# A change to a kernel

A Trainium2 kernel in raw Bass. Each change is traced through the code before it is run; then its result is given, and at the end why.

## The inputs

From the reference program:

~~~python
kernel_name = 'mk_adj_resnorm_d1_adj_r2_959adb'
_drawn_inputs = setup_inputs
def setup_inputs(seed: int=0):
    np.random.seed(seed)
    _w = jnp.asarray
    def _rec_inputs():
        import jax
        import jax.numpy as jnp
        _gk = jax.random.key(seed)
        x = -0.0002928 + 1 * jax.random.normal(jax.random.fold_in(_gk, 1), (8, 1024, 128), jnp.float32)
        _a = jax.random.bernoulli(jax.random.fold_in(_gk, 2), 0.015625, (8, 1024, 1024))
        adj = _a.astype(jnp.int32)
        return (x, adj)
    x, adj = _rec_inputs()
    def _L0_gnn_setup():
        import jax, jax.numpy as jnp
        import numpy as np
        LEAKY_SLOPE = 0.2
        NEG_INF = -9000000000000000.0
        def _edge_scores(h, a_k):
            e = jnp.einsum('bid,bjd->bij', h * a_k[:, 0], h)
            return jax.nn.leaky_relu(e, negative_slope=LEAKY_SLOPE)
        key = jax.random.key(seed)
        k1, k2, k3, k4, k5, k6 = jax.random.split(key, 6)
        B, N, D = (32, 256, 128)
        hidden = jax.random.normal(k1, (B, N, D), dtype=jnp.float32)
        adj = jax.random.randint(k2, (B, N, N), 0, 5, dtype=jnp.int32)
        a_0 = jax.random.normal(k3, (D, 1), dtype=jnp.float32)
        a_1 = jax.random.normal(k4, (D, 1), dtype=jnp.float32)
        a_2 = jax.random.normal(k5, (D, 1), dtype=jnp.float32)
        a_3 = jax.random.normal(k6, (D, 1), dtype=jnp.float32)
        return {'hidden': hidden, 'adj': adj, 'a_0': a_0, 'a_1': a_1, 'a_2': a_2, 'a_3': a_3}
    _L0_gnn_all = _L0_gnn_setup()
    _L0_gnn_in = {k: v for k, v in _L0_gnn_all.items() if k in ('a_0', 'a_1', 'a_2', 'a_3')}
    del _L0_gnn_all
    return {'x': x, 'adj': adj, 'L0_gnn_a_0': _L0_gnn_in['a_0'], 'L0_gnn_a_1': _L0_gnn_in['a_1'], 'L0_gnn_a_2': _L0_gnn_in['a_2'], 'L0_gnn_a_3': _L0_gnn_in['a_3']}
def setup_inputs(seed=0):
    import zlib
    import numpy as np
    out = dict(_drawn_inputs(seed))
    spreads = {}
    factors = {}
    for name, (base, spread) in spreads.items():
        noise = np.random.default_rng([zlib.crc32(name.encode()), seed]).standard_normal(out[name].shape)
        drawn = base * np.exp(spread * noise) if base else spread * noise
        out[name] = jnp.asarray(drawn.astype(out[name].dtype))
    for name, factor in factors.items():
        out[name] = (out[name] * factor).astype(out[name].dtype)
    return out
~~~

## The kernel

This version passes the check below.

~~~python
import concourse.bass as bass
from concourse import mybir
from contextlib import ExitStack
F32 = mybir.dt.float32
F16 = mybir.dt.float16
BF16 = mybir.dt.bfloat16
I32 = mybir.dt.int32
ALU = mybir.AluOpType
ACT = mybir.ActivationFunctionType
AX_X = mybir.AxisListType.X
AX_XY = mybir.AxisListType.XY
P = 128
SLOPE = 0.2
NEG_INF = -9000000000000000.0
EPS = 1e-05
BANK = 512
KINDS = 4
X_SCALE = 2.0 ** 9
AX_SCALE = 2.0 ** 6
A_LIMIT = 8.0
E_SCALE = X_SCALE * AX_SCALE
P_SCALE = 2.0 ** 10
NO_EDGE = 2.0 ** 70
MAX_LIMIT = 1e15
VAR_LIMIT = 1e30
WARM_UP = 7
WARM_GAP = 7
ADJ_SLOTS = 6
MASK_SLOTS = 6
X_SLOTS = 3
ROW_SLOTS = 3
Q = 4
Y_SLOTS = 3 * Q
PREP_FIRST = (0, 2)
PREP = (-1, 2)
PE_MASKED = 0
PLAIN = 3
def gnn_layer(nc, x, adj, a_all, out):
    B, N, D = x.shape
    T = N // P
    xd = x.rearrange("b (t p) d -> b p t d", p=P)
    adjd = adj.rearrange("b (t p) j -> b t p j", p=P)
    outd = out.rearrange("b (t p) d -> b t p d", p=P)
    ctx = ExitStack()
    with ctx:
        def sb(name, shape, dt=F32):
            return ctx.enter_context(nc.sbuf_tensor(name, shape, dt))
        def ps(name, shape, dt=F32):
            return ctx.enter_context(nc.psum_tensor(name, shape, dt))
        def sem(name):
            return ctx.enter_context(nc.semaphore(name))
        ident = sb("ident", [P, P])
        a_cols = sb("a_cols", [P, KINDS])
        g_x = sb("g_x", [P, T, D])
        g_hT = sb("g_hT", [P, N])
        g_ahT = sb("g_ahT", [P, KINDS, P])
        g_adj = sb("g_adj", [P, N], I32)
        g_is_kind = sb("g_is_kind", [P, KINDS, N], I32)
        g_sloped = sb("g_sloped", [P, N])
        g_leaky = sb("g_leaky", [P, N])
        g_scores = sb("g_scores", [P, N])
        g_probs = sb("g_probs", [P, N])
        g_probsT = sb("g_probsT", [P, T, P])
        g_small = sb("g_small", [P, 16])
        g_stats = sb("g_stats", [P, 6])
        g_y = sb("g_y", [P, D])
        g_o = sb("g_o", [P, D])
        ident_zeroed = sem("ident_zeroed")
        ident_ready = sem("ident_ready")
        a_loaded = sem("a_loaded")
        g_x_loaded = sem("g_x_loaded")
        g_adj_loaded = sem("g_adj_loaded")
        g_xT_ready = sem("g_xT_ready")
        g_hT_ready = sem("g_hT_ready")
        g_ahT_ready = sem("g_ahT_ready")
        g_dve_done = sem("g_dve_done")
        g_edges_ready = sem("g_edges_ready")
        g_sloped_ready = sem("g_sloped_ready")
        g_leaky_ready = sem("g_leaky_ready")
        g_selected = sem("g_selected")
        g_negmax_ready = sem("g_negmax_ready")
        g_probs_ready = sem("g_probs_ready")
        g_probsT_ready = sem("g_probsT_ready")
        g_probsT_copied = sem("g_probsT_copied")
        g_out_ready = sem("g_out_ready")
        g_var_ready = sem("g_var_ready")
        g_std_ready = sem("g_std_ready")
        g_o_ready = sem("g_o_ready")
        g_stored = sem("g_stored")
        g_negmax = g_small[:, 0:1]
        g_sum = g_small[:, 1:2]
        g_rsum = g_small[:, 2:3]
        g_meanvar = g_small[:, 3:5]
        g_vareps = g_small[:, 5:6]
        g_std = g_small[:, 6:7]
        g_rstd = g_small[:, 7:8]
        G = B * T
        QUADS = G // Q
        XW = 2 * D + 16
        x_raw = sb("x_raw", [P, X_SLOTS, T, D + 1])
        xs = sb("xs", [P, T, D])
        x_pair = sb("x_pair", [P, 2, T, XW], F16)
        a_0 = sb("a_0", [P, 1])
        a_factor = sb("a_factor", [P, 1])
        warm = sb("warm", [P, BANK], BF16)
        hT = sb("hT", [P, 2, 4, N], F16)
        adj_in = sb("adj_in", [P, ADJ_SLOTS, N], I32)
        mask = sb("mask", [P, MASK_SLOTS, N], BF16)
        ident_bf = sb("ident_bf", [P, P], BF16)
        sloped = sb("sloped", [P, 2, N])
        neg_scores = sb("neg_scores", [P, ROW_SLOTS, N])
        row_min = sb("row_min", [P, G])
        probs = sb("probs", [P, ROW_SLOTS, N])
        pT_hi = sb("pT_hi", [P, 2, N], F16)
        pT_lo = sb("pT_lo", [P, 2, N], F16)
        y = sb("y", [P, Y_SLOTS, D + 4])
        stats = sb("stats", [P, Y_SLOTS, 6])
        mean_var = sb("mean_var", [P, Y_SLOTS, 2])
        eps_part = sb("eps_part", [P, Y_SLOTS])
        std_inv = sb("std_inv", [P, Y_SLOTS])
        neg_mean = sb("neg_mean", [P, Y_SLOTS])
        shift = sb("shift", [P, Y_SLOTS])
        variance = sb("variance", [P, G])
        power = sb("power", [P, Q])
        y_out = sb("y_out", [P, 2, Q, D])
        ones = sb("ones", [P, 1])
        faults = sb("faults", [P, 3 * G + 2])
        fault_count = sb("fault_count", [P, 1])
        fault_flag = sb("fault_flag", [1, 1], I32)
        ps_edge = ps("ps_edge", [P, 2, N])
        ps_trans = ps("ps_trans", [P, T, P])
        ps_out = ps("ps_out", [P, BANK])
        ps_prep = ps("ps_prep", [P, BANK])
        ps_edges = ps_edge[:, 0, :]
        consts_ready = sem("consts_ready")
        ones_ready = sem("ones_ready")
        a_0_loaded = sem("a_0_loaded")
        factor_ready = sem("factor_ready")
        warm_ready = sem("warm_ready")
        first_loaded = [sem(f"first_loaded{k}") for k in range(2)]
        x_loaded = [sem(f"x_loaded{k}") for k in range(X_SLOTS)]
        adj_loaded = [sem(f"adj_loaded{k}") for k in range(ADJ_SLOTS)]
        xs_ready = sem("xs_ready")
        x_high_ready = sem("x_high_ready")
        x_split = sem("x_split")
        pair_landed = [sem(f"pair_landed{k}") for k in range(2)]
        prepT_ready = sem("prepT_ready")
        prep_high_ready = sem("prep_high_ready")
        prep_rest_ready = sem("prep_rest_ready")
        prep_scaled_ready = sem("prep_scaled_ready")
        hT_ready = sem("hT_ready")
        first_adj_loaded = [sem(f"first_adj_loaded{k}") for k in range(2)]
        first_high_ready = sem("first_high_ready")
        first_rest_ready = sem("first_rest_ready")
        first_tile_ready = sem("first_tile_ready")
        mask_ready = sem("mask_ready")
        edges_ready = sem("edges_ready")
        sloped_ready = sem("sloped_ready")
        masked_ready = sem("masked_ready")
        scores_ready = sem("scores_ready")
        probs_ready = sem("probs_ready")
        pT_ready = sem("pT_ready")
        hi_ready = sem("hi_ready")
        lo_ready = sem("lo_ready")
        last_pT_ready = sem("last_pT_ready")
        last_hi_ready = sem("last_hi_ready")
        last_lo_ready = sem("last_lo_ready")
        pv_ready = sem("pv_ready")
        y_ready = sem("y_ready")
        stats_ready = sem("stats_ready")
        moments_ready = sem("moments_ready")
        eps_ready = sem("eps_ready")
        variance_ready = sem("variance_ready")
        std_ready = sem("std_ready")
        neg_mean_ready = sem("neg_mean_ready")
        shift_ready = sem("shift_ready")
        last_out_ready = sem("last_out_ready")
        last_stored = [sem(f"last_stored{k}") for k in range(3)]
        out_ready = sem("out_ready")
        out_stored = [sem(f"out_stored{k}") for k in range(2)]
        faults_step = sem("faults_step")
        faults_ready = sem("faults_ready")
        faults_summed = sem("faults_summed")
        flag_ready = sem("flag_ready")
        block = ctx.enter_context(nc.Block())
        adjg = adj.rearrange("b (t p) j -> (b t) p j", p=P)
        outq = out.rearrange("b (q s p) d -> (b q) p s d", p=P, s=Q)
        def general_sync(sp):
            sp.sem_inc(g_stored, 16)
            with sp.Fori(0, B) as b:
                sp.wait_ge(g_o_ready, b * T + 1)
                sp.dma_start(g_x[:, :, :], xd[bass.ds(b, 1)].rearrange("a p t d -> (a p) t d")).then_inc(g_x_loaded, 16)
                with sp.Fori(0, T) as t:
                    sp.wait_ge(g_ahT_ready, b * T + t + 1)
                    sp.dma_start(g_adj[:, :], adjd[bass.ds(b, 1), bass.ds(t, 1)].rearrange("a c p j -> (a c p) j")).then_inc(g_adj_loaded, 16)
                    sp.wait_ge(g_o_ready, b * T + t + 2)
                    sp.dma_start(outd[bass.ds(b, 1), bass.ds(t, 1)].rearrange("a c p d -> (a c p) d"), g_o[:, :]).then_inc(g_stored, 16)
            sp.wait_ge(g_stored, 16 * B * T + 16)
        def general_tensor(pe):
            pe.sem_inc(g_probsT_ready, 1)
            with pe.Fori(0, B) as b:
                pe.wait_ge(g_x_loaded, b * 16 + 16)
                pe.wait_ge(g_probsT_copied, b * T + 1)
                for t in range(T):
                    last = pe.transpose(ps_trans[:, t, :], g_x[:, t, :], ident[:, :])
                last.then_inc(g_xT_ready, 1)
                pe.wait_ge(g_hT_ready, b + 1)
                pe.nop(nofuse=True)
                with pe.Fori(0, T) as t:
                    pe.wait_ge(g_ahT_ready, b * T + t + 2)
                    for k in range(KINDS):
                        pe.wait_ge(g_leaky_ready, (b * T + t) * KINDS + k + 1)
                        for c in range(0, N, BANK):
                            last = pe.matmul(ps_edges[:, c:c + BANK], g_ahT[:, k, :], g_hT[:, c:c + BANK],
                                             start=True, stop=True)
                        last.then_inc(g_edges_ready, 1)
                    pe.wait_ge(g_probs_ready, b * T + t + 1)
                    for j in range(T):
                        last = pe.transpose(ps_trans[:, j, :], g_probs[:, j * P:(j + 1) * P], ident[:, :])
                    last.then_inc(g_probsT_ready, 1)
                    pe.wait_ge(g_probsT_copied, b * T + t + 2)
                    for j in range(T):
                        last = pe.matmul(ps_out[:, 0:D], g_probsT[:, j, :], g_x[:, j, :],
                                         start=(j == 0), stop=(j == T - 1))
                    last.then_inc(g_out_ready, 1)
        def general_scalar(act):
            with act.Fori(0, B * T) as g:
                for k in range(KINDS):
                    act.wait_ge(g_edges_ready, g * KINDS + k + 1)
                    act.wait_ge(g_leaky_ready, g * KINDS + k + 1)
                    act.activation(g_sloped[:, :], ps_edges[:, :], ACT.Copy, scale=SLOPE).then_inc(g_sloped_ready, 1)
                act.wait_ge(g_negmax_ready, g + 1)
                act.wait_ge(g_probsT_ready, g + 1)
                act.activation(g_probs[:, :], g_scores[:, :], ACT.Exp, bias=g_negmax,
                               accum_out=g_sum).then_inc(g_probs_ready, 1)
                act.wait_ge(g_var_ready, g + 1)
                act.activation(g_std, g_vareps, ACT.Sqrt).then_inc(g_std_ready, 1)
        def general_vector(dve):
            for credited in (g_o_ready, g_ahT_ready, g_leaky_ready, g_probsT_copied):
                dve.sem_inc(credited, 1)
            with dve.Fori(0, B) as b:
                dve.wait_ge(g_xT_ready, b + 1)
                dve.tensor_copy(g_hT[:, :], ps_trans[:, :, :].rearrange("p t d -> p (t d)")).then_inc(g_hT_ready, 1)
                dve.wait_ge(g_hT_ready, b + 1)
                dve.nop(nofuse=True)
                with dve.Fori(0, T) as t:
                    g = b * T + t
                    STEPS = 5
                    dve.wait_ge(g_adj_loaded, g * 16 + 16)
                    dve.memset(g_scores[:, :], NEG_INF)
                    for k in range(KINDS):
                        dve.tensor_scalar(g_ahT[:, k, :], g_hT[:, bass.ds(t * P, P)], a_cols[:, k:k + 1], None, ALU.mult)
                        last = dve.tensor_scalar(g_is_kind[:, k, :], g_adj[:, :], float(k + 1), None, ALU.is_equal)
                    last.then_inc(g_ahT_ready, 1)
                    dve.wait_ge(g_ahT_ready, g + 2)
                    for k in range(KINDS):
                        dve.wait_ge(g_sloped_ready, g * KINDS + k + 1)
                        dve.tensor_tensor(g_leaky[:, :], ps_edges[:, :], g_sloped[:, :], ALU.max).then_inc(g_leaky_ready, 1)
                        dve.wait_ge(g_leaky_ready, g * KINDS + k + 2)
                        dve.nop(nofuse=True)
                        dve.copy_predicated(g_scores[:, :], g_is_kind[:, k, :], g_leaky[:, :]).then_inc(g_selected, 1)
                        dve.wait_ge(g_selected, g * KINDS + k + 1)
                    dve.tensor_reduce(g_negmax, g_scores[:, :], axis=AX_X, op=ALU.max, negate=True).then_inc(g_negmax_ready, 1)
                    dve.wait_ge(g_probsT_ready, g + 2)
                    dve.tensor_copy(g_probsT[:, :, :], ps_trans[:, :, :]).then_inc(g_probsT_copied, 1)
                    dve.reciprocal(g_rsum, g_sum).then_inc(g_dve_done, 1)
                    dve.wait_ge(g_out_ready, g + 1)
                    dve.wait_ge(g_dve_done, g * STEPS + 1)
                    dve.scalar_tensor_tensor(g_y[:, :], ps_out[:, 0:D], g_rsum,
                                             g_x[:, bass.ds(t, 1), :].rearrange("p a d -> p (a d)"),
                                             op0=ALU.mult, op1=ALU.add).then_inc(g_dve_done, 1)
                    dve.wait_ge(g_dve_done, g * STEPS + 2)
                    dve.bn_stats(g_stats[:, :], g_y[:, :]).then_inc(g_dve_done, 1)
                    dve.wait_ge(g_dve_done, g * STEPS + 3)
                    dve.nop(nofuse=True)
                    dve.bn_aggr(g_meanvar, g_stats[:, :]).then_inc(g_dve_done, 1)
                    dve.wait_ge(g_dve_done, g * STEPS + 4)
                    dve.tensor_scalar(g_vareps, g_meanvar[:, 1:2], EPS, None, ALU.add).then_inc(g_var_ready, 1)
                    dve.wait_ge(g_std_ready, g + 1)
                    dve.reciprocal(g_rstd, g_std).then_inc(g_dve_done, 1)
                    dve.wait_ge(g_dve_done, g * STEPS + 5)
                    dve.wait_ge(g_stored, g * 16 + 16)
                    dve.tensor_scalar(g_o[:, :], g_y[:, :], g_meanvar[:, 0:1], g_rstd,
                                      ALU.subtract, ALU.mult).then_inc(g_o_ready, 1)
        def wait_x(eng, b):
            if b == 0:
                for k in range(2):
                    eng.wait_ge(first_loaded[k], 16)
            else:
                eng.wait_ge(x_loaded[b % X_SLOTS], 16 * (b // X_SLOTS + (1 if b % X_SLOTS else 0)))
        def load_adj(sp, g):
            if g >= ADJ_SLOTS:
                sp.wait_ge(mask_ready, g - ADJ_SLOTS + 1)
            s = g % ADJ_SLOTS
            sp.dma_start(adj_in[:, s, :], adjg[g]).then_inc(adj_loaded[s], 16)
        def load_first_half(eng, k):
            h = slice(k * Q, (k + 1) * Q)
            eng.dma_start(x_raw[:, 0, h, 0:D], xd[0, :, h, :]).then_inc(first_loaded[k], 16)
        def load_first_adj(eng, k):
            c = slice(k * BANK, (k + 1) * BANK)
            eng.dma_start(adj_in[:, 0, c], adjg[0][:, c]).then_inc(first_adj_loaded[k], 16)
        def load_x(sp, b):
            if b >= X_SLOTS:
                sp.wait_ge(y_ready, (b - X_SLOTS + 1) * T)
            s = b % X_SLOTS
            sp.dma_start(x_raw[:, s, :, 0:D], xd[b]).then_inc(x_loaded[s], 16)
        def store_out(sp, i):
            sp.wait_ge(out_ready, i + 1)
            sp.dma_start(outq[i], y_out[:, i % 2, :, :]).then_inc(out_stored[i % 2], 16)
        def prep_place(h):
            if h == 1:
                return ps_trans[:, 0:Q, :].rearrange("p t d -> p (t d)")
            return ps_prep[:, :]
        def prepare_transposes(pe, h):
            b, k = h // 2, h % 2
            if b == 0:
                pe.wait_ge(first_loaded[k], 16)
            else:
                wait_x(pe, b)
            if h >= 2:
                pe.wait_ge(hT_ready, h)
            for s in range(Q):
                last = pe.transpose(prep_place(h)[:, s * P:(s + 1) * P], x_raw[:, b % X_SLOTS, Q * k + s, 0:D], ident[:, :])
            last.then_inc(prepT_ready, 1)
        def prep_step(h):
            b, k = h // 2, h % 2
            return T * (b - 1) + (PREP_FIRST[k] if b == 1 else PREP[k])
        def prepare_high(act, h):
            b, half = h // 2, slice(h % 2 * BANK, (h % 2 + 1) * BANK)
            act.wait_ge(prepT_ready, h + 1)
            act.activation(hT[:, b % 2, 0, half], ps_prep[:, :], ACT.Copy, scale=X_SCALE).then_inc(prep_high_ready, 1)
        def prepare_rest(dve, h):
            b, half = h // 2, slice(h % 2 * BANK, (h % 2 + 1) * BANK)
            dve.wait_ge(prep_high_ready, h - 1)
            dve.scalar_tensor_tensor(hT[:, b % 2, 1, half], ps_prep[:, :], X_SCALE, hT[:, b % 2, 0, half],
                                     op0=ALU.mult, op1=ALU.subtract).then_inc(prep_rest_ready, 1)
        def prepare_scaled(act, h):
            b, half = h // 2, slice(h % 2 * BANK, (h % 2 + 1) * BANK)
            act.wait_ge(prep_rest_ready, h - 1)
            act.activation(hT[:, b % 2, 2, half], ps_prep[:, :], ACT.Copy, scale=a_factor[:, 0:1]).then_inc(prep_scaled_ready, 1)
        def prepare_scaled_rest(dve, h):
            b, half = h // 2, slice(h % 2 * BANK, (h % 2 + 1) * BANK)
            dve.wait_ge(prep_scaled_ready, h - 1)
            dve.scalar_tensor_tensor(hT[:, b % 2, 3, half], ps_prep[:, :], a_factor[:, 0:1], hT[:, b % 2, 2, half],
                                     op0=ALU.mult, op1=ALU.subtract).then_inc(hT_ready, 1)
        def first_part(first, end):
            h = first // BANK
            return prep_place(h)[:, first - h * BANK:end - h * BANK]
        def first_high(act, kind, first, end):
            scale = X_SCALE if kind == 0 else a_factor[:, 0:1]
            return act.activation(hT[:, 0, kind, first:end], first_part(first, end), ACT.Copy, scale=scale)
        def first_rest(dve, kind, first, end):
            scale = X_SCALE if kind == 0 else a_factor[:, 0:1]
            return dve.scalar_tensor_tensor(hT[:, 0, kind + 1, first:end], first_part(first, end), scale,
                                            hT[:, 0, kind, first:end], op0=ALU.mult, op1=ALU.subtract)
        def scale_first_x(pool):
            wait_x(pool, 0)
            pool.tensor_scalar(xs[:, :, :], x_raw[:, 0, :, 0:D], X_SCALE, 1.0, ALU.mult, ALU.mult).then_inc(xs_ready, 1)
        def high_first_x(act):
            wait_x(act, 0)
            act.activation(x_pair[:, 0, :, D:2 * D], x_raw[:, 0, :, 0:D], ACT.Copy, scale=X_SCALE).then_inc(x_high_ready, 1)
        def rest_first_x(pool, k):
            half = slice(Q * k, Q * k + Q)
            pool.wait_ge(x_high_ready, 1)
            pool.wait_ge(xs_ready, 1)
            pool.tensor_tensor(x_pair[:, 0, half, 0:D], xs[:, half, :], x_pair[:, 0, half, D:2 * D],
                               ALU.subtract).then_inc(x_split, 1)
        def turn_x(sp, b):
            sp.wait_ge(hT_ready, 2 * b + 2)
            if b >= 2:
                sp.wait_ge(pv_ready, (b - 1) * T)
            for part in range(2):
                sp.dma_start_transpose(x_pair[:, b % 2, :, (1 - part) * D:(2 - part) * D],
                                       hT[:, b % 2, part, :]).then_inc(pair_landed[b % 2], 16)
        def make_first_mask(pool, k):
            c = slice(k * BANK, (k + 1) * BANK)
            pool.wait_ge(first_adj_loaded[k], 16)
            return pool.tensor_scalar(mask[:, 0, c], adj_in[:, 0, c], -1.0, NO_EDGE, ALU.add, ALU.mult)
        def make_mask(pool, g):
            pool.wait_ge(adj_loaded[g % ADJ_SLOTS], 16 * (g // ADJ_SLOTS + (1 if g % ADJ_SLOTS else 0)))
            if g in range(MASK_SLOTS, MASK_SLOTS + PLAIN):
                pool.wait_ge(edges_ready, g - MASK_SLOTS + 1)
            if g >= MASK_SLOTS + PLAIN:
                pool.wait_ge(masked_ready, g - MASK_SLOTS - PLAIN + 1)
            pool.tensor_scalar(mask[:, g % MASK_SLOTS, :], adj_in[:, g % ADJ_SLOTS, :], -1.0, NO_EDGE,
                               ALU.add, ALU.mult).then_inc(mask_ready, 1)
        def masked_on_pe(g):
            return N if g < PLAIN or g == G - 1 else PE_MASKED
        def add_mask(pool, g):
            c = masked_on_pe(g)
            pool.wait_ge(sloped_ready, g + 1)
            pool.wait_ge(mask_ready, g + 1)
            pool.tensor_tensor(sloped[:, g % 2, c:N], sloped[:, g % 2, c:N], mask[:, g % MASK_SLOTS, c:N],
                               ALU.add).then_inc(masked_ready, 1)
        def edges(pe, g):
            b, t = g // T, g % T
            z = ps_edge[:, g % 2, :]
            if g == 0:
                pe.wait_ge(first_tile_ready, 1)
            else:
                pe.wait_ge(hT_ready, 2 * b + 2)
            if g >= 2:
                pe.wait_ge(scores_ready, g - 1)
            rows = slice(t * P, (t + 1) * P)
            covered = masked_on_pe(g)
            def product(kind, m, start, stop):
                for c in range(0, N, BANK):
                    last = pe.matmul(z[:, c:c + BANK], hT[:, b % 2, kind, rows], hT[:, b % 2, m, c:c + BANK],
                                     start=start, stop=stop)
                return last
            def mask_part(stop):
                pe.wait_ge(mask_ready, g + 1)
                for c in range(0, covered, BANK):
                    end = min(c + BANK, covered)
                    last = pe.matmul(z[:, c:end], ident_bf[:, :], mask[:, g % MASK_SLOTS, c:end], start=False, stop=stop)
                return last
            product(2, 0, True, False)
            product(2, 1, False, False)
            if covered == N:
                product(3, 0, False, False)
                last = mask_part(True)
            else:
                last = product(3, 0, False, True)
            last.then_inc(edges_ready, 1)
        def slope(act, g):
            act.wait_ge(edges_ready, g + 1)
            act.activation(sloped[:, g % 2, :], ps_edge[:, g % 2, :], ACT.Relu,
                           scale=(1.0 - SLOPE) / SLOPE).then_inc(sloped_ready, 1)
        def merge(dve, g):
            if masked_on_pe(g) == N:
                dve.wait_ge(sloped_ready, g + 1)
            else:
                dve.wait_ge(masked_ready, g - PLAIN + 1)
            if g >= ROW_SLOTS:
                dve.wait_ge(probs_ready, g - ROW_SLOTS + 1)
            dve.tensor_tensor_reduce(out=neg_scores[:, g % ROW_SLOTS, :], in0=ps_edge[:, g % 2, :], in1=sloped[:, g % 2, :],
                                     scale=-1.0 / E_SCALE, scalar=3.0e38, op0=ALU.add, op1=ALU.min,
                                     accum_out=row_min[:, g:g + 1]).then_inc(scores_ready, 1)
        def exponentials(act, g):
            act.wait_ge(scores_ready, g + 1)
            if g >= ROW_SLOTS:
                act.wait_ge(pT_ready, g - ROW_SLOTS + 1)
            act.activation(probs[:, g % ROW_SLOTS, :], neg_scores[:, g % ROW_SLOTS, :], ACT.Exp, bias=row_min[:, g:g + 1],
                           scale=-1.0).then_inc(probs_ready, 1)
        def transposes(pe, g):
            pe.wait_ge(probs_ready, g + 1)
            if g == 0:
                pe.wait_ge(hT_ready, 2)
            for j in range(T):
                if g >= 1 and j % Q == 0:
                    pe.wait_ge(lo_ready, 2 * (g - 1) + j // Q + 1)
                last = pe.transpose(ps_trans[:, j, :], probs[:, g % ROW_SLOTS, j * P:(j + 1) * P], ident[:, :])
            last.then_inc(pT_ready, 1)
        def split_high(act, g):
            act.wait_ge(pT_ready, g + 1)
            if g >= 2:
                act.wait_ge(pv_ready, g - 1)
            act.activation(pT_hi[:, g % 2, :], ps_trans[:, :, :].rearrange("p t d -> p (t d)"), ACT.Copy,
                           scale=P_SCALE).then_inc(hi_ready, 1)
        def split_rest(dve, g):
            dve.wait_ge(hi_ready, g + 1)
            for k in range(2):
                half = slice(k * BANK, (k + 1) * BANK)
                dve.scalar_tensor_tensor(pT_lo[:, g % 2, half],
                                         ps_trans[:, k * Q:(k + 1) * Q, :].rearrange("p t d -> p (t d)"), P_SCALE,
                                         pT_hi[:, g % 2, half], op0=ALU.mult, op1=ALU.subtract).then_inc(lo_ready, 1)
        def last_transposes(pe, g):
            pe.wait_ge(probs_ready, g + 1)
            pe.wait_ge(scores_ready, g + 1)
            for k in range(2):
                for j in range(k * Q, (k + 1) * Q):
                    last = pe.transpose(ps_edge[:, g % 2, j * P:(j + 1) * P], probs[:, g % ROW_SLOTS, j * P:(j + 1) * P],
                                        ident[:, :])
                last.then_inc(last_pT_ready, 1)
        def last_high(act, g, k):
            half = slice(k * BANK, (k + 1) * BANK)
            act.wait_ge(last_pT_ready, 2 * (g - G + 2) + k + 1)
            act.wait_ge(pv_ready, g - 1)
            act.activation(pT_hi[:, g % 2, half], ps_edge[:, g % 2, half], ACT.Copy, scale=P_SCALE).then_inc(last_hi_ready, 1)
        def last_rest(dve, g, k):
            half = slice(k * BANK, (k + 1) * BANK)
            dve.wait_ge(last_hi_ready, 2 * (g - G + 2) + k + 1)
            dve.scalar_tensor_tensor(pT_lo[:, g % 2, half], ps_edge[:, g % 2, half], P_SCALE, pT_hi[:, g % 2, half],
                                     op0=ALU.mult, op1=ALU.subtract).then_inc(last_lo_ready, 1)
        def gather_place(g):
            return ps_prep if g in (G - 3, G - 1) else ps_out
        def gather(pe, g):
            b = g // T
            if g % T == 0:
                if b == 0:
                    pe.wait_ge(x_split, 2)
                else:
                    pe.wait_ge(pair_landed[b % 2], 32 * ((b + 1) // 2))
            place = gather_place(g)
            if g < G - 2:
                pe.wait_ge(lo_ready, 2 * g + 2)
            if g >= G - 2:
                pe.wait_ge(y_ready, g - 1)
            elif g >= 1 and g != G - 3:
                pe.wait_ge(y_ready, g)
            for j in range(T):
                if g >= G - 2 and j % Q == 0:
                    pe.wait_ge(last_lo_ready, 2 * (g - G + 2) + j // Q + 1)
                pj = slice(j * P, (j + 1) * P)
                pe.matmul(place[:, 0:D + 1], pT_hi[:, g % 2, pj], x_pair[:, b % 2, j, D:2 * D + 1],
                          start=(j == 0), stop=False)
                pe.matmul(place[:, 0:D], pT_hi[:, g % 2, pj], x_pair[:, b % 2, j, 0:D], start=False, stop=False)
                last = pe.matmul(place[:, 0:D + 1], pT_lo[:, g % 2, pj], x_pair[:, b % 2, j, D:2 * D + 1],
                                 start=False, stop=(j == T - 1))
            last.then_inc(pv_ready, 1)
        def residual(dve, g):
            b, t = g // T, g % T
            if g >= Y_SLOTS:
                dve.wait_ge(out_ready, g // Q - 2)
            dve.wait_ge(pv_ready, g + 1)
            dve.scalar_tensor_tensor(y[:, g % Y_SLOTS, 0:D + 1], x_raw[:, b % X_SLOTS, t, :],
                                     gather_place(g)[:, D:D + 1], gather_place(g)[:, 0:D + 1], op0=ALU.mult, op1=ALU.add).then_inc(y_ready, 1)
        def statistics(dve, g):
            dve.wait_ge(y_ready, g + 1)
            dve.bn_stats(stats[:, g % Y_SLOTS, :], y[:, g % Y_SLOTS, 0:D]).then_inc(stats_ready, 1)
        def moments(dve, g):
            dve.wait_ge(stats_ready, g + 1)
            dve.bn_aggr(mean_var[:, g % Y_SLOTS, :], stats[:, g % Y_SLOTS, :]).then_inc(moments_ready, 1)
        def eps_parts(dve, g, count):
            rows = slice(g % Y_SLOTS, g % Y_SLOTS + count)
            dve.wait_ge(y_ready, g + count)
            dve.scalar_tensor_tensor(eps_part[:, rows], y[:, rows, D], EPS, y[:, rows, D],
                                     op0=ALU.mult, op1=ALU.mult).then_inc(eps_ready, 1)
        def variances(dve, n, g, count):
            rows = slice(g % Y_SLOTS, g % Y_SLOTS + count)
            dve.wait_ge(moments_ready, g + count)
            dve.wait_ge(eps_ready, n + 1)
            dve.tensor_tensor(variance[:, g:g + count], mean_var[:, rows, 1], eps_part[:, rows], ALU.add).then_inc(variance_ready, 1)
        def inverse_std(pool, n, g, count):
            rows = slice(g % Y_SLOTS, g % Y_SLOTS + count)
            pool.wait_ge(variance_ready, n + 1)
            pool.tensor_tensor(std_inv[:, rows], variance[:, g:g + count], power[:, 0:count], ALU.pow).then_inc(std_ready, 1)
        def shifts(pool, n, g, count):
            rows = slice(g % Y_SLOTS, g % Y_SLOTS + count)
            pool.tensor_scalar(neg_mean[:, rows], mean_var[:, rows, 0], -1.0, 1.0, ALU.mult, ALU.mult).then_inc(neg_mean_ready, 1)
            pool.wait_ge(std_ready, n + 1)
            pool.wait_ge(neg_mean_ready, n + 1)
            pool.tensor_tensor(shift[:, rows], neg_mean[:, rows], std_inv[:, rows], ALU.mult).then_inc(shift_ready, 1)
        def normalise(act, n, g):
            k = g // Q % 2
            act.wait_ge(shift_ready, n + 1)
            if g >= 2 * Q:
                act.wait_ge(out_stored[k], 16 * (g // (2 * Q)))
            r = g % Y_SLOTS
            return act.activation(y_out[:, k, g % Q, :], y[:, r, 0:D], ACT.Identity, bias=shift[:, r:r + 1],
                                  scale=std_inv[:, r:r + 1])
        def normalise_last(dve, n, g):
            k = g // Q % 2
            dve.wait_ge(std_ready, n + 1)
            dve.wait_ge(out_stored[k], 16 * (g // (2 * Q)))
            r = g % Y_SLOTS
            dve.tensor_scalar(y_out[:, k, g % Q, :], y[:, r, 0:D], mean_var[:, r, 0:1], std_inv[:, r:r + 1],
                              ALU.subtract, ALU.mult).then_inc(last_out_ready, 1)
        def needs_general(eng):
            eng.wait_ge(flag_ready, 1)
            return eng.value_load(fault_flag[0:1, 0:1]) != 0
        @block.sync
        def _(sp):
            sp.dma_start(a_0[:, :], a_all[0]).then_inc(a_0_loaded, 16)
            load_first_half(sp, 1)
            load_first_adj(sp, 1)
            for g in range(1, 4):
                load_adj(sp, g)
            load_x(sp, 1)
            for g in range(4, ADJ_SLOTS):
                load_adj(sp, g)
            load_x(sp, 2)
            for k in range(KINDS):
                sp.dma_start(a_cols[:, k:k + 1], a_all[k]).then_inc(a_loaded, 16)
            for g in range(ADJ_SLOTS, G):
                load_adj(sp, g)
                if g % T == 0 and g // T - 1 in range(1, B - 1):
                    turn_x(sp, g // T - 1)
                if g % T == 4 and g // T + 1 in range(X_SLOTS, B):
                    load_x(sp, g // T + 1)
                if g % Q == 3 and g >= 5 * Q:
                    store_out(sp, g // Q - 5)
            turn_x(sp, B - 1)
            for i in range(QUADS - 5, QUADS - 1):
                store_out(sp, i)
            sp.wait_ge(out_ready, QUADS)
            sp.dma_start(outq[QUADS - 1][:, 0:2, :], y_out[:, 1, 0:2, :]).then_inc(last_stored[0], 16)
            sp.wait_ge(last_out_ready, 2)
            sp.dma_start(outq[QUADS - 1][:, 3, :], y_out[:, 1, 3, :]).then_inc(last_stored[2], 16)
            sp.wait_ge(out_stored[0], 16 * QUADS // 2)
            sp.wait_ge(out_stored[1], 16 * (QUADS // 2 - 1))
            general_needed = needs_general(sp)
            for k in range(3):
                sp.wait_ge(last_stored[k], 16)
            with sp.If(general_needed):
                general_sync(sp)
        @block.gpsimd
        def _(pool):
            pool.memset(ident[:, :], 0.0).then_inc(ident_zeroed, 1)
            pool.memset(power[:, :], -0.5)
            pool.memset(ones[:, :], 1.0)
            pool.wait_ge(ident_zeroed, 1)
            pool.affine_select(out=ident[:, :], in_=ident[:, :], compare_op=ALU.not_equal, fill=1.0, base=0,
                               pattern=[[-1, P]], channel_multiplier=1).then_inc(ident_ready, 1)
            pool.wait_ge(ident_ready, 1)
            pool.tensor_copy(ident_bf[:, :], ident[:, :]).then_inc(consts_ready, 1)
            pool.memset(x_pair[:, :, :, 2 * D:2 * D + 2], X_SCALE)
            pool.memset(x_raw[:, :, :, D:D + 1], 0.0)
            pool.memset(faults[:, 3 * G + 1:3 * G + 2], float(G)).then_inc(ones_ready, 1)
            scale_first_x(pool)
            make_first_mask(pool, 0)
            make_first_mask(pool, 1).then_inc(mask_ready, 1)
            make_mask(pool, 1)
            make_mask(pool, 2)
            for k in range(2):
                rest_first_x(pool, k)
            make_mask(pool, 3)
            make_mask(pool, 4)
            for g in range(G):
                if g % Q == 2 and g >= Q:
                    inverse_std(pool, g // Q - 1, g - Q - 2, Q)
                if g % Q == 3 and g >= Q:
                    shifts(pool, g // Q - 1, g - Q - 3, Q)
                if g + 3 < G - 1:
                    add_mask(pool, g + 3)
                if g + 5 < G:
                    make_mask(pool, g + 5)
            inverse_std(pool, QUADS - 1, G - Q, 2)
            shifts(pool, QUADS - 1, G - Q, 2)
            inverse_std(pool, QUADS, G - 2, 1)
            inverse_std(pool, QUADS + 1, G - 1, 1)
        @block.tensor
        def _(pe):
            def keep_warm(count):
                for _ in range(count):
                    pe.matmul(ps_out[:, :], warm[:, 0:P], warm[:, :], start=True, stop=True)
            pe.wait_ge(warm_ready, 1)
            keep_warm(WARM_UP)
            pe.wait_ge(ident_ready, 1)
            for h in range(2):
                prepare_transposes(pe, h)
            keep_warm(WARM_GAP)
            pe.wait_ge(consts_ready, 1)
            edges(pe, 0)
            edges(pe, 1)
            edges(pe, 2)
            transposes(pe, 0)
            pe.wait_ge(ones_ready, 1)
            for g in range(G):
                for h in range(2, 2 * B):
                    if g == prep_step(h):
                        prepare_transposes(pe, h)
                if g + 3 < G:
                    edges(pe, g + 3)
                if g + 1 < G - 2:
                    transposes(pe, g + 1)
                elif g + 1 < G:
                    last_transposes(pe, g + 1)
                gather(pe, g)
            pe.wait_ge(faults_ready, 1)
            pe.matmul(ps_out[0:1, 0:1], fault_count[:, :], ones[:, :], start=True, stop=True).then_inc(faults_summed, 1)
            with pe.If(needs_general(pe)):
                general_tensor(pe)
        @block.scalar
        def _(act):
            load_first_half(act, 0)
            load_first_adj(act, 0)
            act.wait_ge(prepT_ready, 1)
            first_high(act, 0, 0, BANK)
            act.wait_ge(factor_ready, 1)
            first_high(act, 2, 0, P).then_inc(first_high_ready, 1)
            act.wait_ge(prepT_ready, 2)
            first_high(act, 0, BANK, N).then_inc(first_high_ready, 1)
            act.wait_ge(first_rest_ready, 1)
            first_high(act, 2, P, BANK).then_inc(first_high_ready, 1)
            act.wait_ge(first_tile_ready, 1)
            first_high(act, 2, BANK, N).then_inc(first_high_ready, 1)
            high_first_x(act)
            slope(act, 0)
            slope(act, 1)
            exponentials(act, 0)
            slope(act, 2)
            split_high(act, 0)
            exponentials(act, 1)
            for g in range(G):
                for h in range(2, 2 * B):
                    if g == prep_step(h):
                        prepare_high(act, h)
                    if g == prep_step(h) + 1:
                        prepare_scaled(act, h)
                if g + 3 < G:
                    slope(act, g + 3)
                if g + 1 < G - 2:
                    split_high(act, g + 1)
                elif g + 1 < G:
                    for k in range(2):
                        last_high(act, g + 1, k)
                if g + 2 < G - 1:
                    exponentials(act, g + 2)
                if g + 3 == G - 1:
                    exponentials(act, g + 3)
                if g >= Q + 3:
                    done = normalise(act, (g - 3) // Q - 1, g - Q - 3)
                    if g % Q == 2:
                        done.then_inc(out_ready, 1)
            for s in range(G - Q - 3, G - 2):
                done = normalise(act, s // Q, s)
                if s in (G - Q - 1, G - 3):
                    done.then_inc(out_ready, 1)
            act.wait_ge(last_out_ready, 1)
            act.dma_start(outq[QUADS - 1][:, 2, :], y_out[:, 1, 2, :]).then_inc(last_stored[1], 16)
            with act.If(needs_general(act)):
                general_scalar(act)
        @block.vector
        def _(dve):
            dve.memset(warm[:, :], 0.0).then_inc(warm_ready, 1)
            dve.wait_ge(a_0_loaded, 16)
            dve.tensor_scalar(a_factor[:, :], a_0[:, :], SLOPE * AX_SCALE, 1.0, ALU.mult, ALU.mult).then_inc(factor_ready, 1)
            dve.wait_ge(factor_ready, 1)
            dve.tensor_reduce(faults[:, 3 * G:3 * G + 1], a_0[:, :], axis=AX_X, op=ALU.max, apply_absolute_value=True)
            dve.wait_ge(first_high_ready, 1)
            first_rest(dve, 0, 0, BANK)
            first_rest(dve, 2, 0, P).then_inc(first_rest_ready, 1)
            dve.wait_ge(first_high_ready, 2)
            first_rest(dve, 0, BANK, N).then_inc(first_tile_ready, 1)
            dve.wait_ge(first_high_ready, 3)
            first_rest(dve, 2, P, BANK)
            dve.wait_ge(first_high_ready, 4)
            first_rest(dve, 2, BANK, N).then_inc(hT_ready, 2)
            merge(dve, 0)
            merge(dve, 1)
            for g in range(G):
                for h in range(2, 2 * B):
                    if g == prep_step(h) + 1:
                        prepare_rest(dve, h)
                    if g == prep_step(h) + 2:
                        prepare_scaled_rest(dve, h)
                if g < G - 2:
                    split_rest(dve, g)
                else:
                    for k in range(2):
                        last_rest(dve, g, k)
                if g in range(1, G - 1):
                    residual(dve, g - 1)
                if g >= 2:
                    moments(dve, g - 2)
                if g in range(1, G - 1):
                    statistics(dve, g - 1)
                if g % Q == 0 and g >= Q:
                    eps_parts(dve, g - Q, Q)
                if g % Q == 1 and g >= Q:
                    variances(dve, g // Q - 1, g - Q - 1, Q)
                if g + 2 < G - 1:
                    merge(dve, g + 2)
                if g + 3 == G - 1:
                    merge(dve, g + 3)
            eps_parts(dve, G - Q, 2)
            variances(dve, QUADS - 1, G - Q, 2)
            dve.tensor_scalar(faults[:, 3 * G:3 * G + 1], faults[:, 3 * G:3 * G + 1], A_LIMIT, None, ALU.is_ge)
            dve.tensor_scalar(faults[:, 0:G], row_min[:, :], MAX_LIMIT, None, ALU.is_ge)
            residual(dve, G - 2)
            statistics(dve, G - 2)
            eps_parts(dve, G - 2, 1)
            moments(dve, G - 2)
            variances(dve, QUADS, G - 2, 1)
            dve.tensor_scalar(faults[:, G:2 * G], row_min[:, :], -MAX_LIMIT, None, ALU.is_le)
            residual(dve, G - 1)
            statistics(dve, G - 1)
            eps_parts(dve, G - 1, 1)
            moments(dve, G - 1)
            variances(dve, QUADS + 1, G - 1, 1)
            normalise_last(dve, QUADS, G - 2)
            dve.wait_ge(variance_ready, QUADS + 2)
            dve.tensor_scalar(faults[:, 2 * G:3 * G], variance[:, :], VAR_LIMIT, -1.0, ALU.is_lt, ALU.mult).then_inc(faults_step, 1)
            normalise_last(dve, QUADS + 1, G - 1)
            dve.wait_ge(faults_step, 1)
            dve.tensor_reduce(fault_count[:, :], faults[:, :], axis=AX_X, op=ALU.add).then_inc(faults_ready, 1)
            dve.wait_ge(faults_summed, 1)
            dve.tensor_copy(fault_flag[:, :], ps_out[0:1, 0:1]).then_inc(flag_ready, 1)
            with dve.If(needs_general(dve)):
                dve.wait_ge(a_loaded, 16 * KINDS)
                general_vector(dve)
def kernel(x, adj, L0_gnn_a_0, L0_gnn_a_1, L0_gnn_a_2, L0_gnn_a_3):
    import numpy as np
    import concourse.bacc as bacc
    from concourse.bass_utils import run_bass_kernel_spmd
    given = {"x": x, "adj": adj, "a_0": L0_gnn_a_0, "a_1": L0_gnn_a_1, "a_2": L0_gnn_a_2, "a_3": L0_gnn_a_3}
    nc = bacc.Bacc("TRN2", target_bir_lowering=False, num_devices=1)
    arrays, aps = {}, {}
    for name, a in given.items():
        a = np.ascontiguousarray(a)
        arrays[f"in_{name}"] = a
        aps[name] = nc.dram_tensor(f"in_{name}", a.shape, mybir.dt.from_np(a.dtype), kind="ExternalInput").ap()
    out = nc.dram_tensor("out", arrays["in_x"].shape, mybir.dt.from_np(arrays["in_x"].dtype), kind="ExternalOutput").ap()
    gnn_layer(nc, aps["x"], aps["adj"], [aps[f"a_{k}"] for k in range(4)], out)
    r = run_bass_kernel_spmd(nc, [arrays], core_ids=[0])
    return r.results[0]["out"]
~~~

## The check

Each version is built for the chip and then run in the instruction-level simulator with its race detector on. The run must end, and the outputs must be finite and agree with the reference within bounds. A version can fail by a data race, a semaphore race, a deadlock, NaN or inf, wrong values, a read of memory that it has not written, or a refusal by the build. The simulator fills memory that was never written with NaN and refuses most reads of bytes that still belong to an earlier tile.

## Change 1, to the kernel above

~~~diff
--- before.py
+++ after.py
@@ -32,7 +32,7 @@
 Q = 4
 Y_SLOTS = 3 * Q
 PREP_FIRST = (0, 2)
-PREP = (-1, 2)
+PREP = (-3, 1)
 PE_MASKED = 0
 PLAIN = 3
 def gnn_layer(nc, x, adj, a_all, out):
@@ -171,6 +171,7 @@
         moments_ready = sem("moments_ready")
         eps_ready = sem("eps_ready")
         variance_ready = sem("variance_ready")
+        last_variance_ready = sem("last_variance_ready")
         std_ready = sem("std_ready")
         neg_mean_ready = sem("neg_mean_ready")
         shift_ready = sem("shift_ready")
@@ -495,9 +496,9 @@
             if g < G - 2:
                 pe.wait_ge(lo_ready, 2 * g + 2)
             if g >= G - 2:
-                pe.wait_ge(y_ready, g - 1)
+                pe.wait_ge(eps_ready, g - 1)
             elif g >= 1 and g != G - 3:
-                pe.wait_ge(y_ready, g)
+                pe.wait_ge(eps_ready, g)
             for j in range(T):
                 if g >= G - 2 and j % Q == 0:
                     pe.wait_ge(last_lo_ready, 2 * (g - G + 2) + j // Q + 1)
@@ -521,19 +522,22 @@
         def moments(dve, g):
             dve.wait_ge(stats_ready, g + 1)
             dve.bn_aggr(mean_var[:, g % Y_SLOTS, :], stats[:, g % Y_SLOTS, :]).then_inc(moments_ready, 1)
-        def eps_parts(dve, g, count):
+        def eps_parts(dve, g):
+            r = g % Y_SLOTS
+            dve.wait_ge(y_ready, g + 1)
+            dve.scalar_tensor_tensor(eps_part[:, r:r + 1], y[:, r, D:D + 1], EPS, gather_place(g)[:, D:D + 1],
+                                     op0=ALU.mult, op1=ALU.mult).then_inc(eps_ready, 1)
+        def variances(eng, g, count, signal):
             rows = slice(g % Y_SLOTS, g % Y_SLOTS + count)
-            dve.wait_ge(y_ready, g + count)
-            dve.scalar_tensor_tensor(eps_part[:, rows], y[:, rows, D], EPS, y[:, rows, D],
-                                     op0=ALU.mult, op1=ALU.mult).then_inc(eps_ready, 1)
-        def variances(dve, n, g, count):
-            rows = slice(g % Y_SLOTS, g % Y_SLOTS + count)
-            dve.wait_ge(moments_ready, g + count)
-            dve.wait_ge(eps_ready, n + 1)
-            dve.tensor_tensor(variance[:, g:g + count], mean_var[:, rows, 1], eps_part[:, rows], ALU.add).then_inc(variance_ready, 1)
+            eng.wait_ge(moments_ready, g + count)
+            eng.wait_ge(eps_ready, g + count)
+            eng.tensor_tensor(variance[:, g:g + count], mean_var[:, rows, 1], eps_part[:, rows], ALU.add).then_inc(signal, 1)
         def inverse_std(pool, n, g, count):
             rows = slice(g % Y_SLOTS, g % Y_SLOTS + count)
-            pool.wait_ge(variance_ready, n + 1)
+            if n < QUADS - 1:
+                pool.wait_ge(variance_ready, n + 1)
+            else:
+                pool.wait_ge(last_variance_ready, n - QUADS + 2)
             pool.tensor_tensor(std_inv[:, rows], variance[:, g:g + count], power[:, 0:count], ALU.pow).then_inc(std_ready, 1)
         def shifts(pool, n, g, count):
             rows = slice(g % Y_SLOTS, g % Y_SLOTS + count)
@@ -618,6 +622,7 @@
             make_mask(pool, 4)
             for g in range(G):
                 if g % Q == 2 and g >= Q:
+                    variances(pool, g - Q - 2, Q, variance_ready)
                     inverse_std(pool, g // Q - 1, g - Q - 2, Q)
                 if g % Q == 3 and g >= Q:
                     shifts(pool, g // Q - 1, g - Q - 3, Q)
@@ -745,32 +750,28 @@
                 if g >= 2:
                     moments(dve, g - 2)
                 if g in range(1, G - 1):
+                    eps_parts(dve, g - 1)
                     statistics(dve, g - 1)
-                if g % Q == 0 and g >= Q:
-                    eps_parts(dve, g - Q, Q)
-                if g % Q == 1 and g >= Q:
-                    variances(dve, g // Q - 1, g - Q - 1, Q)
                 if g + 2 < G - 1:
                     merge(dve, g + 2)
                 if g + 3 == G - 1:
                     merge(dve, g + 3)
-            eps_parts(dve, G - Q, 2)
-            variances(dve, QUADS - 1, G - Q, 2)
+            variances(dve, G - Q, 2, last_variance_ready)
             dve.tensor_scalar(faults[:, 3 * G:3 * G + 1], faults[:, 3 * G:3 * G + 1], A_LIMIT, None, ALU.is_ge)
             dve.tensor_scalar(faults[:, 0:G], row_min[:, :], MAX_LIMIT, None, ALU.is_ge)
             residual(dve, G - 2)
+            eps_parts(dve, G - 2)
             statistics(dve, G - 2)
-            eps_parts(dve, G - 2, 1)
             moments(dve, G - 2)
-            variances(dve, QUADS, G - 2, 1)
+            variances(dve, G - 2, 1, last_variance_ready)
             dve.tensor_scalar(faults[:, G:2 * G], row_min[:, :], -MAX_LIMIT, None, ALU.is_le)
             residual(dve, G - 1)
             statistics(dve, G - 1)
-            eps_parts(dve, G - 1, 1)
+            eps_parts(dve, G - 1)
             moments(dve, G - 1)
-            variances(dve, QUADS + 1, G - 1, 1)
+            variances(dve, G - 1, 1, last_variance_ready)
             normalise_last(dve, QUADS, G - 2)
-            dve.wait_ge(variance_ready, QUADS + 2)
+            dve.wait_ge(last_variance_ready, 3)
             dve.tensor_scalar(faults[:, 2 * G:3 * G], variance[:, :], VAR_LIMIT, -1.0, ALU.is_lt, ALU.mult).then_inc(faults_step, 1)
             normalise_last(dve, QUADS + 1, G - 1)
             dve.wait_ge(faults_step, 1)
~~~

### Trace

1. The hunks in diff order.
- `PREP = (-3, 1)` moves the later prep steps of `ps_prep` and `hT`.
- A semaphore `last_variance_ready` is added.
- `gather` waits on `eps_ready` in place of `y_ready`.
- `eps_parts` becomes per tile and reads column D of `gather_place(g)` in PSUM. `variances` takes an engine and a signal. `inverse_std` picks one of two semaphores.
- Pool calls `variances` at g % 4 == 2.
- In the DVE loop, `eps_parts(g - 1)` comes before `statistics`, and the quad calls are removed.
- The DVE tail is reordered, and its wait becomes `last_variance_ready, 3`.

2. Constants: B=8, T=8, G=64, QUADS=16. For b >= 2, even h runs at 8(b-1)-3 and odd h at 8(b-1)+1.
- h=4 gives transposes and high at 5, scaled and rest at 6, scaled_rest at 7.
- h=5 gives 9, 10, 11. h=6 gives 13. h=15 gives 49, 50, 51.
- `PREP_FIRST` leaves h=2 at 0..2 and h=3 at 2..4.

No two h share a stage in one iteration. `prepare_transposes` waits `hT_ready, h`, so `ps_prep` has been fully read by h-1 before it is rewritten.

3. Does the earlier prep overwrite `hT[:, b % 2]` while batch b-2 still uses it? The last edges of batch b-2 are tile 8(b-1)-1, issued by PE at iteration 8(b-1)-4, one iteration before the new step. For b=2 this is tile 7 at iteration 4, with prep at 5. ACT runs `slope(act, 7)` at its iteration 4, behind `edges_ready, 8`, before `prepare_high` at 5. DVE writes only behind `prep_high_ready`. The margin is one iteration, but semaphores enforce it.

4. Another reader of that slot is the DMA of `turn_x(b-2)`. PE waits for `pair_landed` in `gather` at g = 8(b-2), before its iteration 8(b-1)-3, and `prepT_ready` carries that order to ACT. For b=3, `turn_x(1)` has landed by PE iteration 8, and prep is at 13. Batch 0 has no `turn_x`.

5. Could waiting earlier for x close a cycle? For b=3, PE at 13 waits `x_loaded[0]`.
- `load_x(3)` follows `load_adj(20)` on SP, which needs `mask_ready` 15, that is mask 14, made at Pool iteration 9.
- Pool iteration 9 needs `sloped_ready` 13, hence edges 12 at PE iteration 9.
- `load_x(3)` also waits `y_ready, 8`: the residual of tile 7, at DVE iteration 8.

All of these lie before 13. For a later b=7, PE waits at 45. SP reaches `load_adj(52)` once mask 46 is made at Pool 41, after `store_out(7)` at its g=51. Quad 7 ends in ACT iteration 38. The residual needed is tile 39, at DVE 40. Batch 2's x is loaded without such a wait. No cycle appears.

6. Can ACT, DVE and PE block each other at the new steps? At 5, `prepare_high` waits the PE transposes at the top of 5. PE reaches there after `gather(4)`, which needs DVE iteration 4 only. DVE's `prepare_rest` at 6 waits ACT 5. ACT's `prepare_scaled` at 6 waits the top of DVE 6, and DVE's scaled rest at 7 waits ACT 6. Edges of tile 16 run at PE iteration 13 with `hT_ready` 6, produced by h=5 at DVE 11. The chain always moves forward.

7. The new `eps_parts` operands: `y[:, r, D:D + 1]` is SBUF, EPS is an immediate, and `gather_place(g)[:, D:D + 1]` is the only PSUM tensor input. The Trainium skill, on PSUM, allows a VectorE instruction at most one such input, so this is legal. Shapes are all [P, 1].

On values, `x_raw` column D is zeroed by `pool.memset(x_raw[:, :, :, D:D + 1], 0.0)` and the loads write 0:D only. Thus y[D] = 0*S + S = S, and the product stays S*EPS*S. The instruction waits `y_ready, g + 1`, covering its own engine's read after write.

8. Is the PSUM column rewritten, or its bank touched, while eps reads it? `gather(g)` waits `eps_ready, g`, so eps of tile g-1 is finished, and eps follows the residual on DVE.
- g=1 waits 1, which is eps(0).
- g=30 waits 30.
- g=60 waits 60.
- g=61 uses `ps_prep` and waits for nothing; eps(60) reads `ps_out`, another bank. The last prep reader of `ps_prep`, h=15, is behind the `hT_ready` 16 that edges already waited on.
- g=62 uses `ps_out` and waits 61: eps(60).
- g=63 uses `ps_prep` and waits 62: eps(61).

The final fault matmul into `ps_out` waits `faults_ready`, after eps(62). Every bank handover is covered.

9. Liveness of that wait: `gather(g)` needs eps(g-1) in DVE iteration g, behind `split_rest(g)`, `residual(g-1)` and `moments(g-2)`. These need ACT's `split_high(g)` of iteration g-1 and `gather(g-1)`. At the end, eps(61) is in DVE iteration 62, needing gather 61 and no later gather. `range(1, G - 1)` gives eps 0..61, and the tail adds 62 and 63.

10. Pool `variances` runs at g=6, 10, ..., 62, with tiles 0..3 up to 56..59. At 6 it waits moments 4 and eps 4: DVE iterations 5 and 4. At 62 it waits 60, reached in DVE iteration 61. DVE iteration g-1 needs no add_mask beyond g+1, made at Pool g-2, and moments precedes that merge. All operands are SBUF, so GpSimd may read them. `inverse_std` waits `variance_ready, n + 1`, which the Trainium skill's GPSIMD page demands where cores differ and which also orders the pipeline.

11. Slot reuse: does DVE's eps(g+12) or moments(g+12) overwrite what Pool reads? `residual` at g=12 waits `out_ready, 1`. That comes from ACT after `shift_ready`, from Pool after `std_ready`, after `variance_ready`. Pool's reads of `eps_part` and `mean_var` for quad 0 are therefore finished. At g=60 the wait is 13, covering tiles 48..51, exactly the slots reused.

12. Signals: `variance_ready` is now Pool only, n=0..14, values 1..15. `last_variance_ready` is DVE only. n=15, 16, 17 wait 1, 2, 3. No semaphore has mixed incrementers.

13. The suspicious tail: DVE reads all of `variance[:, :]`, but its wait counts only its own three writes. Columns 0..59 come from Pool. Before that read, `normalise_last(dve, QUADS, G - 2)` waits `std_ready, 17`. Pool gives the 17th only after it waited `variance_ready` 15 for quad 14. The order is transitive and complete.

14. The tail's `variances(dve, 60, 2)` waits moments 62 and eps 62. moments(61) is in DVE iteration 63 and eps(61) in 62. Pool's `shifts` reads `mean_var` for 60 and 61 behind `inverse_std`'s wait on that signal. The later single-tile calls wait 63 and 64 of each. No step has lost its producer.

15. Weighing: no fault was found. The riskiest accesses are the new PSUM read, closed by `pe.wait_ge(eps_ready, g)` and its tail form, and the earlier `hT` overwrite, closed by ACT's `edges_ready` wait in `slope`. The forecast is that the version passes.

Verdict before the run: it passes the check (chance of passing: 92 in 100).

### Result

The version passed the check. It also gave the right result on a Trainium2 chip.

## Why change 1 passed

A near version failed with a semaphore race:

~~~text
SemaphoreRace: DVE (I-5762) increments semaphore 170:variance_ready from 15 to 16 and is not ordered after Pool (I-835)'s wait for it >= 15, which can be met by Pool (I-833) (incremented it to 15) and also by this update: on hardware the wait may pass after either.
~~~

From that version to this one:

~~~diff
--- before.py
+++ after.py
@@ -172,4 +172,5 @@
         eps_ready = sem("eps_ready")
         variance_ready = sem("variance_ready")
+        last_variance_ready = sem("last_variance_ready")
         std_ready = sem("std_ready")
         neg_mean_ready = sem("neg_mean_ready")
@@ -527,12 +528,15 @@
             dve.scalar_tensor_tensor(eps_part[:, r:r + 1], y[:, r, D:D + 1], EPS, gather_place(g)[:, D:D + 1],
                                      op0=ALU.mult, op1=ALU.mult).then_inc(eps_ready, 1)
-        def variances(eng, g, count):
+        def variances(eng, g, count, signal):
             rows = slice(g % Y_SLOTS, g % Y_SLOTS + count)
             eng.wait_ge(moments_ready, g + count)
             eng.wait_ge(eps_ready, g + count)
-            eng.tensor_tensor(variance[:, g:g + count], mean_var[:, rows, 1], eps_part[:, rows], ALU.add).then_inc(variance_ready, 1)
+            eng.tensor_tensor(variance[:, g:g + count], mean_var[:, rows, 1], eps_part[:, rows], ALU.add).then_inc(signal, 1)
         def inverse_std(pool, n, g, count):
             rows = slice(g % Y_SLOTS, g % Y_SLOTS + count)
-            pool.wait_ge(variance_ready, n + 1)
+            if n < QUADS - 1:
+                pool.wait_ge(variance_ready, n + 1)
+            else:
+                pool.wait_ge(last_variance_ready, n - QUADS + 2)
             pool.tensor_tensor(std_inv[:, rows], variance[:, g:g + count], power[:, 0:count], ALU.pow).then_inc(std_ready, 1)
         def shifts(pool, n, g, count):
@@ -619,5 +623,5 @@
             for g in range(G):
                 if g % Q == 2 and g >= Q:
-                    variances(pool, g - Q - 2, Q)
+                    variances(pool, g - Q - 2, Q, variance_ready)
                     inverse_std(pool, g // Q - 1, g - Q - 2, Q)
                 if g % Q == 3 and g >= Q:
@@ -753,5 +757,5 @@
                 if g + 3 == G - 1:
                     merge(dve, g + 3)
-            variances(dve, G - Q, 2)
+            variances(dve, G - Q, 2, last_variance_ready)
             dve.tensor_scalar(faults[:, 3 * G:3 * G + 1], faults[:, 3 * G:3 * G + 1], A_LIMIT, None, ALU.is_ge)
             dve.tensor_scalar(faults[:, 0:G], row_min[:, :], MAX_LIMIT, None, ALU.is_ge)
@@ -760,5 +764,5 @@
             statistics(dve, G - 2)
             moments(dve, G - 2)
-            variances(dve, G - 2, 1)
+            variances(dve, G - 2, 1, last_variance_ready)
             dve.tensor_scalar(faults[:, G:2 * G], row_min[:, :], -MAX_LIMIT, None, ALU.is_le)
             residual(dve, G - 1)
@@ -766,7 +770,7 @@
             eps_parts(dve, G - 1)
             moments(dve, G - 1)
-            variances(dve, G - 1, 1)
+            variances(dve, G - 1, 1, last_variance_ready)
             normalise_last(dve, QUADS, G - 2)
-            dve.wait_ge(variance_ready, QUADS + 2)
+            dve.wait_ge(last_variance_ready, 3)
             dve.tensor_scalar(faults[:, 2 * G:3 * G], variance[:, :], VAR_LIMIT, -1.0, ALU.is_lt, ALU.mult).then_inc(faults_step, 1)
             normalise_last(dve, QUADS + 1, G - 1)
~~~

The weakest place is the quad-14 handoff on Pool. `variances(pool, g - Q - 2, Q, variance_ready)` runs at g = 6, 10, ..., 62, giving 15 increments, and `inverse_std` for n = 14 waits `variance_ready` >= 15.

In the near version DVE's tail call `variances(dve, G - Q, 2)` raised the same semaphore. It waits only for `moments_ready` and `eps_ready` at 62, both raised by DVE. No wait reaching it requires Pool's fifteenth `variances` or the wait after it; even `residual`'s `out_ready` wait stops at 13, quad 12. DVE's update could therefore arrive with Pool's count at 14 and satisfy >= 15 before columns 56..59 were complete. The message shows this: DVE's update from 15 to 16 is not ordered after Pool's wait, which either update can meet.

Here `.then_inc(signal, 1)` separates the counts. Pool alone raises `variance_ready` to 15; DVE alone raises `last_variance_ready` to 3. `inverse_std` waits on the latter for n = 15, 16, 17. DVE's fault test still sees columns 0..59 complete: `normalise_last` first waits `std_ready` at 17, reached only after Pool passed the wait for 15.

The rule comes from the message: an increment that could meet an earlier wait must be ordered after that wait or after the increments that the wait counted. In the starting kernel DVE alone raised `variance_ready`, in queue order.

The trace in hindsight. Step 12 decides the matter: it separates the two incrementers and matches n = 15, 16, 17 with waits 1, 2, 3. Step 13 supplies what the split removes from DVE's final wait, namely that Pool's columns are complete, through `std_ready` at 17. The recount agrees: 15 quad calls on Pool, three calls on DVE, `eps_parts` for tiles 0..61 in the loop and 62, 63 in the tail. The pass also agrees with steps 3 to 6 on the earlier prep and step 8 on the PSUM handover. No step rests on left-out lines.

To carry over. When part of a computation moves to another engine, check every semaphore that both engines would now raise: an increment from one must be ordered after any wait it could satisfy in place of the other's, or after the increments that such a wait counted. After splitting such a semaphore, check that a final wait which counted both producers is still covered.
